# A change to a kernel

A Trainium2 kernel in raw Bass. Each change is traced through the code before it is run; then its result is given, and at the end why.

## The inputs

From the reference program:

~~~python
kernel_name = 'mk_decoder_preln_d1_seqx_r8_a13c59'
~~~

The reference program's inputs, by name, type and shape:

~~~text
x: float32 [4, 256, 256]
itok_BxS_13_99985: int32 [4, 256]
ctx_2048: float32 [4, 256, 256]
L0_attn_wq_codes: float32 [256, 2048]
L0_attn_wq_scales: float32 [8, 2048]
L0_attn_bq: float32 [2048]
L0_attn_wk_codes: float32 [256, 2048]
L0_attn_wk_scales: float32 [8, 2048]
L0_attn_bk: float32 [2048]
L0_attn_wv_codes: float32 [256, 2048]
L0_attn_wv_scales: float32 [8, 2048]
L0_attn_bv: float32 [2048]
L0_attn_wo_codes: float32 [2048, 256]
L0_attn_wo_scales: float32 [64, 256]
L0_attn_bo: float32 [256]
L0_ffn_router_w: float32 [32, 256]
L0_ffn_bias: float32 [32]
L0_ffn_w_gate: float32 [32, 256, 128]
L0_ffn_w_up: float32 [32, 256, 128]
L0_ffn_w_down: float32 [32, 128, 256]
L0_ffn_sw_gate: float32 [256, 128]
L0_ffn_sw_up: float32 [256, 128]
L0_ffn_sw_down: float32 [128, 256]
~~~

## The kernel

This version passes the check below. Parts that the changes do not touch are left out, as marked.

~~~python
from contextlib import ExitStack
import concourse.bass as bass
from concourse import mybir
F32 = mybir.dt.float32
F32R = mybir.dt.float32r
F16 = mybir.dt.float16
BF16 = mybir.dt.bfloat16
U32 = mybir.dt.uint32
I32 = mybir.dt.int32
ALU = mybir.AluOpType
ACT = mybir.ActivationFunctionType
AX = mybir.AxisListType
P = 128
T = 1024
D = 256
NT = T // P
KT = D // P
B, S = 4, 256
H, HD = 16, 128
FEAT = H * HD
QB = 32
G = H // 2
PAIRS = 2 * B
SCALE = float(HD) ** -0.5
EPS = 1e-5
NROUTE = 4
VOCAB = 12500
HALF = 512
NH = T // HALF
HT = NT // NH
SEGS = T // NH // P + NROUTE - 1
WAIT_ROWS, WAIT_COPY = 6, 10
WAIT_LAST, WAIT_RANKS = 6, 7
PARTS = 4
NSEG = NH * SEGS
NE, TOPK, FI = 32, 4, 128
SLOTS = 128
TILES = (T * TOPK + NE * (SLOTS - 1)) // SLOTS + 1
STEPS = 8
USED, LAST = TILES - 1, STEPS - 1
TRIPS = TILES // STEPS
PACK = 4
AHEAD_FROM = 3 * STEPS
RING_AT = {6: 2, 10: 3, 14: 4, 18: 5}
AHEAD_AT = {j: n for n, j in enumerate((7, 8, 9, 11, 12, 13, 15, 16, 17, 19))}
ROWS = T * TOPK // SLOTS
ROW_TRIPS = ROWS // STEPS
LAST_AT, NEED_AT = 20, 22
SUM_FROM = ROWS + 3
HOT = NT // 2
assert TRIPS * STEPS == TILES == 64 and STEPS == 2 * PACK
CH = TOPK * NT
EW = 3 * D
Q, K, V, W = 0, 1, 2, 3
H0, VC, H1, WC = 0, 1, 2, 3
def wait(eng, sem, value):
    if isinstance(value, int) and value <= 0:
        return
    eng.wait_ge(sem, value)
def apart(eng):
    eng.nop(nofuse=True)
LAST_SUMS = [(0, 0), (0, 1), (1, 0), (1, 1), (0, 2), (0, 3), (1, 2), (1, 3)]
LAST_ORDER = [(0, 0), (0, 1), (1, 0), (1, 1), (0, 2), (0, 3), (1, 2), (1, 3)]
def slot_tiles(first, last):
    if last:
        return [[("qk", Q, 1, 0), ("w", W, 0, 0)],
                [("qk", K, 1, 0), ("w", W, 0, 1)],
                [("qk", Q, 1, 1), ("v", V, 0, 0)],
                [("v", V, 0, 1), None],
                [("qk", K, 1, 1), ("v", V, 0, 2)],
                [("v", V, 0, 3), None],
                [None, ("w", W, 1, 0)],
                [("w", W, 1, 1), ("w", W, 0, 2), ("w", W, 0, 3), ("w", W, 1, 2), ("w", W, 1, 3)]]
    s = [[("qk", Q, 1, 0), ("w", W, 0, 0)],
         [("qk", K, 1, 0), ("w", W, 0, 1)],
         [("qk", Q, 1, 1), ("v", V, 0, 0)],
         [("v", V, 0, 1), ("w", W, 0, 2)],
         [("v", V, 0, 2), ("qk", K, 1, 1)],
         [("v", V, 0, 3), ("w", W, 0, 3)],
         [("next", Q, 0, 0), ("next", K, 0, 0)],
         [("next", Q, 0, 1), ("next", K, 0, 1)]]
    def tile(t):
        if first and t[0] == "w":
            return ("ctx", None, 0, t[3])
        return t
    return [[tile(t) for t in slot] for slot in s]
PREP_SLOTS = {1: H0, 5: VC, 6: H1, 7: WC}
FIRST_PREP_SLOTS = {3: H0, 5: VC, 6: H1, 7: WC}
WARM, WARM_AGAIN = 20, 7
TURN, ATTEND = 2, 3
DRAIN = ATTEND
PRO_TILES = [("next", Q, 0, 0), ("next", K, 0, 0), ("next", Q, 0, 1), ("next", K, 0, 1)]
class Plan:
    def __init__(self, g):
        self.g = g
        self.first = isinstance(g, int) and g == 0
        self.last = isinstance(g, int) and g == G - 1
        self.slots = slot_tiles(self.first, self.last)
        n = 0
        self.tiles = []
        start = 4 + 16 * g
        for i, slot in enumerate(self.slots):
            for place, t in enumerate(slot):
                if t is not None:
                    self.tiles.append((i, t, start + n, n, place))
                    n += 1
    def pair_of(self, i):
        if self.last and 0 <= i < PAIRS:
            return LAST_ORDER[i]
        return i % PAIRS // B, i % B
    def of_slot(self, i, place):
        if i < 0:
            return [] if self.first else [(("prev", K, 0, 1), None, 1, False)]
        return [(t, number, pos, t[0] == "w" and t[2] == 1) for s, t, number, pos, at in self.tiles if s == i and at == place]
    def pair(self, i):
        return self.g * PAIRS + i
    def qk_count(self, t):
# ... lines 118 to 158 left out
def decoder_layer(nc, a, out):
    ctx = ExitStack()
    with ctx:
        def sb(name, shape, dt=F32):
            return ctx.enter_context(nc.sbuf_tensor(name, shape, dt))
        def sem(name):
            return ctx.enter_context(nc.semaphore(name))
# ... lines 166 to 189 left out
        dest = sb("dest", [P, NT], I32)
# ... lines 191 to 196 left out
        before = sb("before", [P, P], BF16)
# ... lines 198 to 266 left out
        sel = later("sel", [P, NT, NE])
        top = later("top", [P, NT, 8])
        topi = later("topi", [P, NT, 8], U32)
        chosen = later("chosen", [P, 2, TOPK, HOT], F16)
        two = later("two", [P, 2, NE, 2, HOT], F16)
        member = later("member", [P, 2, NE, HOT], BF16)
        before_e = later("before_e", [P, NE])
        place = later("place", [P, 2, NE, HOT], F16)
        placed = later("placed", [P, 2, NE, TOPK * HOT], F16)
        sum_16 = later("sum_16", [P, 2, NE // 2, TOPK * HOT], F16)
        sum_8 = later("sum_8", [P, 2, NE // 4, TOPK * HOT], F16)
        slot_i = later("slot_i", [P, CH], I32)
        part_i = later("part_i", [P, 2, CH], I32)
        part_h = later("part_h", [P, 2, CH], F16)
        in_tile = later("in_tile", [P, ROWS, CH], F16)
        in_slot = later("in_slot", [P, SLOTS, CH], F16)
        over = later("over", [P, NE, NT])
        tiles_e = later("tiles_e", [P, NE])
        end_e = later("end_e", [P, NE])
        short = later("short", [P, NE])
        past = later("past", [TILES, NE])
        skipped = later("skipped", [TILES, NE])
        of_tile = later("of_tile", [TILES, 2])
        row_of = later("row_of", [TILES, 2])
        xT_all = nc.alloc_sbuf_tensor_at("xT_all", [P, KT, (ROWS + 1) * SLOTS], F32, offset=rows_at)
        rows_end = rows_at + KT * (ROWS + 1) * SLOTS * 4
        assert cursor[0] <= rows_end
        cursor[0] = rows_end
        score_at = cursor[0]
        score = later("score", [P, NT, NE])
        hot = later("hot", [P, 2, NE, TOPK, HOT], F16)
        work = later("work", [P, NE, TOPK, HOT])
        slot_f = later("slot_f", [P, CH])
        extra_e = later("extra_e", [P, NE])
        extra = later("extra", [P, CH])
        y_f = later("y_f", [P, 2, TOPK, HOT])
        gain = later("gain", [P, NT, TOPK])
        ordered, factor = tab[:, :, 0:TOPK], tab[:, :, TOPK:]
        unsorted = later("unsorted", [P, NT, 8])
        y_slot = later("y_slot", [P, NT, TOPK], I32)
        y_kt = later("y_kt", [P, TOPK, NT])
        last_of = later("last_of", [TOPK * NT, 1])
        need_f = later("need_f", [1, TOPK])
        need = later("need", [1, TOPK], I32)
        same = later("same", [P, NT, TOPK, TOPK])
        gsum = later("gsum", [P, NT])
        source = later("source", [P, ROWS], I32)
        column_of = later("column_of", [1, TILES], I32)
        offset_of = later("offset_of", [1, TILES], I32)
        xT = later("xT", [P, 4, KT, SLOTS])
        ysb = later("ysb", [P, STEPS, D])
        xg = x_in
        shared = prob[:, :, :, :].rearrange("p a q k -> p (a q k)").rearrange("p (t d) -> p t d", t=NT)
        gact = x_in[:, 0:2, :]
        gm = prob[:, 0:2, :, :].rearrange("p a q k -> p a (q k)")[:, :, 0:D]
        gu_hi = pT_hi[:, 0, :, :]
        gu_lo = pT_hi[:, 1, :, :]
        OUT_PAIRS = [slice(t, t + 2) for t in range(0, NT, 2)]
        zeros = sb("zeros", [1, P], BF16)
        tok_id = sb("tok_id", [P, CH], F16)
        d_x = [sem(f"d_x{half}") for half in range(2)]
        d_b, d_bo, d_tok, d_cw = sem("d_b"), sem("d_bo"), sem("d_tok"), sem("d_cw")
        d_w = [sem(f"d_w{c}") for c in range(4)]
        d_out = sem("d_out")
        p_const = sem("p_const")
        p_kind = sem("p_kind")
        p_own, p_bounds, p_dest, p_seg, p_root = sem("p_own"), sem("p_bounds"), sem("p_dest"), sem("p_seg"), sem("p_root")
        t_rank, v_rank, v_sorted = sem("t_rank"), sem("v_rank"), sem("v_sorted")
        d_xs = [sem(f"d_xs{half}") for half in range(NH)]
        d_xa = [sem(f"d_xa{t}") for t in range(NT)]
        d_x2, d_xt = sem("d_x2"), sem("d_xt")
        a_copy, t_turn, t_tab = sem("a_copy"), sem("t_turn"), sem("t_tab")
        p_rows = sem("p_rows")
        p_many = sem("p_many")
        p_wm, p_q = sem("p_wm"), sem("p_q")
        a_wh = sem("a_wh")
        p_wl = sem("p_wl")
        v_ln = sem("v_ln")
        a_sd = sem("a_sd")
        t_ln, a_ln, v_lnlo = sem("t_ln"), sem("a_ln"), sem("v_lnlo")
        t_b, v_b = sem("t_b"), sem("v_b")
        t_sc = sem("t_sc")
        v_max = sem("v_max")
        a_exp = sem("a_exp")
        v_ri, v_p = sem("v_ri"), sem("v_p")
        t_pT, a_pT, v_pT = sem("t_pT"), sem("a_pT"), sem("v_pT")
        t_o, a_o, v_o = sem("t_o"), sem("a_o"), sem("v_o")
        t_j = sem("t_j")
        a_qk, v_qk = sem("a_qk"), sem("v_qk")
        a_v, v_v = sem("a_v"), sem("v_v")
        v_w = sem("v_w")
        a_c, v_c = sem("a_c"), sem("v_c")
        t_z, a_z = sem("t_z"), sem("a_z")
        v_t = sem("v_t")
        a_g, v_g = sem("a_g"), sem("v_g")
        t_y, v_y = sem("t_y"), sem("v_y")
        d_r, d_sw, d_h = sem("d_r"), sem("d_sw"), sem("d_h")
        d_m = sem("d_m")
        t_rw, v_rw = sem("t_rw"), sem("v_rw")
        a_hf, v_hf = sem("a_hf"), sem("v_hf")
        t_r, a_r, v_r = sem("t_r"), sem("a_r"), sem("v_r")
        t_gu, a_s, v_h = sem("t_gu"), sem("a_s"), sem("v_h")
        t_hT, a_hT, t_dn = sem("t_hT"), sem("a_hT"), sem("t_dn")
        v_sh, y_out = sem("v_sh"), sem("y_out")
        t_x, v_x = sem("t_x"), sem("v_x")
        d_g = [sem(f"d_g{u}") for u in range(STEPS)]
        d_y = [sem(f"d_y{u}") for u in range(STEPS)]
        d_spare = sem("d_spare")
        d_yg = [[sem(f"d_yg{t}_{k}") for k in range(TOPK)] for t in range(NT)]
        v_own = sem("v_own")
        v_cmb = sem("v_cmb")
        a_sh, a_row, v_slot, y_done = sem("a_sh"), sem("a_row"), sem("v_slot"), sem("y_done")
        S_SORTED, S_TAB, S_LAST, S_MOST, S_NEED = 1, 2, 3, 4, 5
        bX, bG, bH, bY = bank[0:2], bank[2:4], bank[4:6], bank[6:8]
        SH = NT
        DEEP = ROWS
        def gate_bank(j):
            return bG[j % 2] if j < DEEP else bank[(j + 2) % 4]
        def ring(j):
            return j % 2 if j < DEEP else j % 4
        def used_by(j):
            return SH + (j - 2 if j < DEEP + 2 else j - 4) + 1
        def shared_bank(n):
            return bank[2 + n % 3][:, 0:2 * FI]
        xs_dram = nc.dram_tensor("xs_dram", (T, D), F32, kind="Internal").ap()
        x2_dram = nc.dram_tensor("x2_dram", (T, D + 2 * TOPK), F32, kind="Internal").ap()
        h_dram = nc.dram_tensor("h_dram", (T, D), F32, kind="Internal").ap()
        y_dram = nc.dram_tensor("y_dram", (TILES * SLOTS, D), F32, kind="Internal").ap()
        x_rows = a["x"].rearrange("b s d -> (b s) d").rearrange("(t p) d -> p t d", p=P)
        out_rows = out.rearrange("b s d -> (b s) d").rearrange("(t p) d -> p t d", p=P)
        codes = [a[f"w{n}_codes"].rearrange("(p t) n -> p t n", p=P) for n in "qkv"]
        scales = [a[f"w{n}_scales"] for n in "qkv"]
        wo_codes = a["wo_codes"].rearrange("(h p) n -> p h n", p=P)
        def load_chunk(eng, c, g, parts=(Q, K), what=("codes", "scales")):
            def spread(rows):
                times = P // rows.shape[0]
                return rows.unsqueeze(1).to_broadcast([rows.shape[0], times, rows.shape[1]])
            if c in (H0, H1):
                col = g * (2 * HD) + (0 if c == H0 else HD)
                for m in parts:
                    j = (Q, K).index(m)
                    if "codes" in what:
                        eng.dma_start(st_c[c][:, KT * j:KT * j + KT, :], codes[m][:, :, bass.ds(col, HD)]).then_inc(d_w[c], 16)
                    if "scales" in what:
                        eng.dma_start(st_s[c][:, j, :], spread(scales[m][:, bass.ds(col, HD)])).then_inc(d_w[c], 16)
            elif c == VC:
                col = g * (2 * HD)
                dst_c = st_c[c][:, :, :].rearrange("p (t n) e -> p t (n e)", t=KT)
                dst_s = st_s[c][:, 0:2, :].rearrange("p n e -> p (n e)")
                eng.dma_start(dst_c, codes[V][:, :, bass.ds(col, 2 * HD)]).then_inc(d_w[c], 16)
                eng.dma_start(dst_s, spread(scales[V][:, bass.ds(col, 2 * HD)])).then_inc(d_w[c], 16)
            else:
                dst_c = st_c[c][:, :, :].rearrange("p (h n) e -> p h (n e)", h=2)
                dst_s = st_s[c][:, :, :].rearrange("p (h n) e -> p h (n e)", h=2)
                eng.dma_start(dst_c, wo_codes[:, bass.ds(g * 2, 2), :]).then_inc(d_w[c], 16)
                for hp in range(2):
                    eng.dma_start(dst_s[:, hp, :],
                                  spread(a["wo_scales"][bass.ds(g * 8 + hp * 4, 4), :])).then_inc(d_w[c], 16)
        DMAS = {H0: 4, VC: 2, H1: 4, WC: 3}
        LN_KINDS = [(n, half) for n in range(3) for half in range(NH)]
        POWER = [(1, 1), (2, 1)]
        BY_POOL = (2, 0)
        def ln_steps(n, half):
            return 2 * HT + 1 + (0 if (n, half) == BY_POOL else (4 if (n, half) in POWER else 5) + HT)
        def ln_done(n, half):
            return sum(ln_steps(*kind) for kind in LN_KINDS[:LN_KINDS.index((n, half)) + 1])
        def ln_start(n, half):
            return ln_done(n, half) - ln_steps(n, half)
        def ln_ready(eng, n, half, count):
            if (n, half) == BY_POOL:
                eng.wait_ge(p_rows, count)
            else:
                eng.wait_ge(v_ln, ln_done(n, half) - HT + count)
        def ln_root(pool, n, half):
            pool.wait_ge(v_ln, ln_start(n, half) + 2 * HT + 1)
            hs = slice(half * HT, (half + 1) * HT)
            pool.tensor_tensor(rstd[:, hs], var[:, hs], minus_half[:, hs], ALU.pow).then_inc(p_root, 1)
        R_MEMBER, R_PLACED = 1, 3
# ... lines 445 to 451 stand in the diff
        TURN_AT = bank[4:6]
        def y_at(n):
            return ENDS[half_of(n)][n % SEGS % 2][:, 0:D]
        def half_of(n):
            return n // SEGS
        def word(n):
            return n + n // SEGS
        PIECES = 16
        block = ctx.enter_context(nc.Block())
        @block.sync
        def _(sp):
            def load_x(eng, half):
                ts = slice(half * HT, (half + 1) * HT)
                eng.dma_start(x_in[:, ts, :], x_rows[:, ts, :]).then_inc(d_x[half], 16)
            load_x(sp, 0)
            load_chunk(sp, H0, 0, (Q, K), ("codes",))
            sp.wait_ge(d_x[0], 16)
            load_x(sp, 1)
            load_chunk(sp, H1, 0)
            load_chunk(sp, VC, 0)
            sp.dma_start(cw[:, :, :, :], a["ctx"].rearrange("e (t p) d -> p e t d", p=P)).then_inc(d_cw, 16)
            for c, n in ((H0, 1), (H1, 2), (VC, 3)):
                sp.wait_ge(p_wl, n)
                load_chunk(sp, c, 1)
            load_chunk(sp, WC, 0)
            sp.dma_start(bo_b[:, :], a["bo"].unsqueeze(0).to_broadcast([P, D])).then_inc(d_bo, 16)
            sp.dma_start(tok[:, :], a["tok"].rearrange("b s -> (b s)").rearrange("(t p) -> p t", p=P),
                         allow_slow_non_contiguous=True).then_inc(d_tok, 16)
            sp.dma_start(rw_rows[:, :], a["router_w"]).then_inc(d_r, 16)
            sp.dma_start(rb[:, :], a["bias"].unsqueeze(0).to_broadcast([P, NE])).then_inc(d_r, 16)
            sp.dma_start(sgu[:, :, 0, :], a["sw_gate"].rearrange("(t p) i -> p t i", p=P)).then_inc(d_sw, 16)
            sp.dma_start(sgu[:, :, 1, :], a["sw_up"].rearrange("(t p) i -> p t i", p=P)).then_inc(d_sw, 16)
            sp.dma_start(sdn[:, :], a["sw_down"]).then_inc(d_sw, 16)
            def reload(g, chunks):
                for c in chunks:
                    sp.wait_ge(p_wl, g * 4 + 3 + {H0: 1, VC: 2, H1: 3, WC: 4}[c])
                    load_chunk(sp, c, g + (1 if c == WC else 2))
            reload(0, (H0, VC, H1, WC))
            with sp.Fori(1, G - 2) as g:
                reload(g, (H0, VC, H1, WC))
            reload(G - 2, (WC,))
            spare = y_dram.rearrange("(n r) d -> n r d", r=T)
            for n in range(TILES * SLOTS // T):
                sp.dma_start(spare[n], a["x"].rearrange("b s d -> (b s) d")).then_inc(d_spare, 16)
            for half in range(NH):
                sp.wait_ge(d_xs[half], 16 * HT)
                for t in range(half * HT, (half + 1) * HT):
                    sp.dma_start(x_acc[:, t, :], xs_dram.rearrange("(t p) d -> t p d", p=P)[t]).then_inc(d_xa[t], 16)
            sp.wait_ge(v_w, 4 * G + 1)
            sp.wait_ge(p_seg, 1)
            EB = NE // 4
            for q in range(4):
                es = slice(q * EB, (q + 1) * EB)
                gate = a["w_gate"][es, :, :].rearrange("e (t p) i -> p e t i", p=P)
                up = a["w_up"][es, :, :].rearrange("e (t p) i -> p e t i", p=P)
                down = a["w_down"][es, :, :].rearrange("e p d -> p e d")
                gu = moe_w[:, es, 0:2 * D].rearrange("p e (t m) -> p e t m", t=KT)
                for t in range(KT):
                    sp.dma_start(gu[:, :, t, 0:FI], gate[:, :, t, :]).then_inc(d_m, 16)
                    sp.dma_start(gu[:, :, t, FI:2 * FI], up[:, :, t, :]).then_inc(d_m, 16)
                sp.dma_start(moe_w[:, es, 2 * D:EW], down).then_inc(d_m, 16)
            for half in range(2):
                ts = slice(half * HT, (half + 1) * HT)
                ln_ready(sp, 2, half, HT)
                sp.dma_start(h_dram.rearrange("(t p) d -> p t d", p=P)[:, ts, :], h_row[:, ts, :]).then_inc(d_h, 16)
            sp.wait_ge(d_spare, 16 * (TILES * SLOTS // T))
            for u in range(STEPS):
                sp.sem_inc(d_y[u], 16)
# ... lines 520 to 523 left out
            def store(it, last=False):
                first = isinstance(it, int) and it == 0
                for u in range(LAST if last else STEPS):
                    if isinstance(it, int) and it == 1 and u == 6:
                        sp.wait_ge(v_slot, S_TAB)
                        sp.wait_ge(v_sh, NT)
                        sp.dma_start(x2_dram.rearrange("(t p) d -> p t d", p=P), x_all[:, :, :]).then_inc(d_x2, 16)
                    sp.wait_ge(y_out, it * STEPS + u + 1)
                    sp.dma_start(y_dram[bass.ds((it * STEPS + u) * SLOTS, SLOTS), :], ysb[:, u, :]).then_inc(d_y[u], 16)
# ... lines 533 to 547 left out
        def _(pool):
# ... lines 549 to 618 left out
            def places():
# ... lines 620 to 632 left out
                for half in range(NH):
                    hs = slice(half * HT, (half + 1) * HT)
                    ins = pool.tensor_scalar(dest[:, hs], spot_1[:, hs], float(half * HALF), None, ALU.add)
# ... lines 636 to 639 left out
                for half in range(NH):
                    ins = pool.tensor_tensor(passed[:, half, :, :], bounds[:, half, :].unsqueeze(1).to_broadcast([P, n, n]),
                                             sorted_b[:, half, :].unsqueeze(2).to_broadcast([P, n, n]), ALU.subtract)
                own(ins)
                own(pool.tensor_scalar(passed[:, :, :, :], passed[:, :, :, :], 0.0, None, ALU.is_ge))
                over = passed[:, :, :, :].rearrange("p h i (g r) -> p (h i) g r", g=2)
                own(pool.tensor_tensor(passed_2[:, :, :], over[:, :, :, 1], over[:, :, :, 2], ALU.add))
                own(pool.tensor_tensor(passed_3[:, :, :], passed_2[:, :, :], over[:, :, :, 3], ALU.add))
                counts = passed_3[:, :, :].rearrange("p (h i) g -> p h i g", h=NH)
                pool.tensor_scalar(seg_expert[:, :, :], counts[:, :, :, 1], float(KT * D), None, ALU.mult)
                own(pool.tensor_tensor(tile_of[:, :, :], counts[:, :, :, 0], tile_base[:, :, :], ALU.add))
                pool.tensor_scalar(seg_copy[:, :, :], tile_of[:, :, :], float(2 * KT * P), None, ALU.mult)
                pool.tensor_scalar(seg_row[:, :, :], tile_of[:, :, :], float(D + 2 * TOPK), None, ALU.mult)
                own(pool.tensor_scalar(slot_of[:, :, :], counts[:, :, :, 0], float(P), tile_no[:, 0:1], ALU.mult, ALU.add))
                pool.tensor_tensor(past_low[:, :, :], slot_of[:, :, 0:SEGS], sorted_b[:, :, 0:SEGS], ALU.add)
                own(pool.tensor_tensor(past_high[:, :, :], slot_of[:, :, 0:SEGS], sorted_b[:, :, 1:], ALU.add))
                pool.tensor_scalar(past_low[:, :, :], past_low[:, :, :], 0.0, None, ALU.is_ge)
                own(pool.tensor_scalar(past_high[:, :, :], past_high[:, :, :], 0.0, None, ALU.is_lt))
                pool.tensor_tensor(seg_mask[:, :, :], past_low[:, :, :], past_high[:, :, :], ALU.mult).then_inc(p_seg, 1)
            def scatter(half):
                pool.wait_ge(p_dest, 1)
                for t in range(half * HT, (half + 1) * HT):
                    if t % 2 == 0:
                        pool.wait_ge(v_w, Plan(G - 1).w_done_count(t // 2, True))
                    pool.indirect_dma_start(out=xs_dram, out_offset=bass.IndirectOffsetOnAxis(ap=dest[:, t:t + 1], axis=0),
                                            in_=x_acc[:, t, :], in_offset=None).then_inc(d_xs[half], 16)
            def constants():
                pool.iota(steps_of[:, :], pattern=[[SLOTS, NT]], base=0, channel_multiplier=0,
                          allow_small_or_imprecise_dtypes=True).then_inc(p_const, 1)
                pool.iota(tile_no[:, :], pattern=[[0, 1]], base=0, channel_multiplier=1,
                          allow_small_or_imprecise_dtypes=True).then_inc(p_const, 1)
                pool.iota(tile_at[:, :], pattern=[[0, 1]], base=0, channel_multiplier=SLOTS,
                          allow_small_or_imprecise_dtypes=True).then_inc(p_const, 1)
                pool.memset(ones_f[:, :], 1.0).then_inc(p_const, 1)
                pool.iota(tok_id[:, :].rearrange("p (h k t) -> p h k t", h=2, k=TOPK), pattern=[[P * HOT, 2], [0, TOPK], [P, HOT]],
                          base=-T, channel_multiplier=1, allow_small_or_imprecise_dtypes=True).then_inc(p_const, 1)
                pool.memset(ones[:, :], 1.0).then_inc(p_const, 1)
                pool.wait_ge(p_const, 9)
                pool.affine_select(out=before[:, :], in_=ones[:, :], compare_op=ALU.is_gt, fill=0.0,
                                   base=0, pattern=[[1, P]], channel_multiplier=-1).then_inc(p_const, 1)
            def body(pl):
                g = pl.g
                if pl.last:
                    places()
                for c in ((WC,) if pl.last else (H0, VC, H1, WC)):
                    ahead = 0 if c == WC else 1
                    prep(c, pl.weights(c, ahead), (g + ahead) * (16 * DMAS[c]) + 16 * DMAS[c], H0 if pl.last else c)
                    if pl.first and c == H0:
                        add_bias()
                    if pl.first and c == WC:
                        constants()
                        kinds()
                if pl.last:
                    scatter(0)
                    segments()
            for g in range(G):
                body(Plan(g))
            scatter(1)
            ln_root(pool, 1, 1)
            for n in range(PIECES):
                wait(pool, t_z, min(n + 1, NSEG))
                some = SLOTS // PIECES
                pool.iota(iota_s[:, n * some:(n + 1) * some, :], pattern=[[1, some], [0, CH]], base=n * some, channel_multiplier=0,
                          allow_small_or_imprecise_dtypes=True).then_inc(p_many, 1)
                if n == SEGS + 1:
                    ln_pool(pool, 2, 0)
            ln_root(pool, 2, 1)
            pool.wait_ge(d_h, 32)
# ... lines 708 to 719 stand in the diff
            apart(pool)
            needed = [pool.value_load(need[0:1, k:k + 1], min_val=1, max_val=TILES) for k in range(TOPK)]
            pool.wait_ge(d_xt, 16 * NT)
            own(pool.tensor_scalar(y_slot[:, :, :], ordered, -1.0, None, ALU.mult))
            for n, (t, k) in enumerate(gather_order):
                if k == 2:
                    pool.wait_ge(t_x, ROWS)
                if k == 3:
# ... lines 728 to 733 stand in the diff
        def ln_vector(dve, n, half, src):
            base = ln_start(n, half)
            tiles = range(half * HT, (half + 1) * HT)
            hs = slice(half * HT, (half + 1) * HT)
            def statistics(some=tiles):
                for t in some:
                    if n == 1:
                        dve.wait_ge(d_xa[t], 16)
                    dve.bn_stats(bn[:, t, :], src[:, t, :]).then_inc(v_ln, 1)
            def variances():
                for i, t in enumerate(tiles):
                    dve.wait_ge(v_ln, base + i + 1)
                    dve.bn_aggr(mv[:, t, :], bn[:, t, :]).then_inc(v_ln, 1)
                dve.wait_ge(v_ln, base + 2 * HT)
                dve.tensor_scalar(var[:, hs], mv[:, hs, 1], EPS, None, ALU.add).then_inc(v_ln, 1)
            def reciprocals():
                k = base + 2 * HT + 1
                if (n, half) in POWER:
                    dve.wait_ge(p_root, POWER.index((n, half)) + 1)
                else:
                    dve.wait_ge(a_sd, 2 * n + half + 1)
                    k += 1
                    dve.reciprocal(rstd[:, hs], sd[:, hs]).then_inc(v_ln, 1)
                    dve.wait_ge(v_ln, k)
                dve.tensor_tensor(nt1[:, hs], rstd[:, hs], rstd[:, hs], ALU.mult).then_inc(v_ln, 1)
                dve.wait_ge(v_ln, k + 1)
                dve.tensor_tensor(nt1[:, hs], nt1[:, hs], var[:, hs], ALU.mult).then_inc(v_ln, 1)
                dve.wait_ge(v_ln, k + 2)
                dve.tensor_scalar(nt1[:, hs], nt1[:, hs], -0.5, 1.5, ALU.mult, ALU.add).then_inc(v_ln, 1)
                dve.wait_ge(v_ln, k + 3)
                dve.tensor_tensor(rstd[:, hs], rstd[:, hs], nt1[:, hs], ALU.mult).then_inc(v_ln, 1)
                dve.wait_ge(v_ln, k + 4)
            def rows(some=tiles):
                for t in some:
                    o, i = h_row[:, t, :], src[:, t, :]
                    if n == 0:
                        o, i = o.rearrange("p (k c) -> p k c", k=KT), i.rearrange("p (c k) -> p k c", k=KT)
                    dve.tensor_scalar(o, i, mv[:, t, 0:1], rstd[:, t:t + 1],
                                      ALU.subtract, ALU.mult).then_inc(v_ln, 1)
            return statistics, variances, reciprocals, rows
        def ln_scalar(act, n, half):
            act.wait_ge(v_ln, ln_start(n, half) + 2 * HT + 1)
            hs = slice(half * HT, (half + 1) * HT)
            act.activation(sd[:, hs], var[:, hs], ACT.Sqrt).then_inc(a_sd, 1)
        def fetch_table(act, function, at=0):
            act.activation(table[:, at:at + 1], zeros[:, 0:1], function)
        def ln_tensor(pe, n, half, banks):
            for kt in range(KT):
                for i in range(HT):
                    t = half * HT + i
                    ln_ready(pe, n, half, i + 1)
                    mm = pe.transpose(banks[kt][:, i * P:i * P + P], h_row[:, t, kt * P:kt * P + P], ident[:, :])
                mm.then_inc(t_ln, 1)
        def ln_high(act, n, half, banks):
            for kt in range(KT):
                act.wait_ge(t_ln, 4 * n + 2 * half + kt + 1)
                if n == 0:
                    act.copy(hT_hi[:, kt, half * HALF:(half + 1) * HALF], banks[kt][:, :]).then_inc(a_ln, 1)
                else:
                    act.copy(hT_tiles[:, half * HT:(half + 1) * HT, 0, kt, :],
                             banks[kt][:, :].rearrange("p (t s) -> p t s", t=HT)).then_inc(a_ln, 1)
        def ln_low(dve, n, half, banks):
            sl = slice(half * HALF, (half + 1) * HALF)
            for kt in range(KT):
                dve.wait_ge(a_ln, 4 * n + 2 * half + kt + 1)
                if n == 0:
                    dve.tensor_tensor(hT_lo[:, kt, sl], banks[kt][:, :], hT_hi[:, kt, sl], ALU.subtract).then_inc(v_lnlo, 1)
# ... lines 801 to 806 left out
        def _(pe):
# ... lines 808 to 958 left out
            def kind_part(c, n, kt):
                e = pe.snap(at[word(n) % STEPS], min_val=0, max_val=(NROUTE - 1) * KT * D)
                return c[:, :, :, :].rearrange("p e k d -> p (e k d)")[:, bass.ds(e + kt * D, D)]
# ... lines 962 to 1010 left out
            def gate_up(o, e, xT_of):
                for kt in range(KT):
                    w = sgu[:, kt, :, :].rearrange("p a i -> p (a i)") if e is None else \
                        moe_w[:, :, :].rearrange("p e m -> p (e m)")[:, bass.ds(e + kt * 2 * FI, 2 * FI)]
# ... lines 1015 to 1018 left out
            def down(n, e):
                w = moe_w[:, :, :].rearrange("p e m -> p (e m)")[:, bass.ds(e + 2 * D, D)]
# ... lines 1021 to 1118 left out
            def row_turn(j, u, it):
                wait(pe, d_g[u], it * 16 + 16)
# ... lines 1121 to 1197 left out
        def _(act):
# ... lines 1199 to 1209 left out
            def proj_high(pl, t, number, pos):
# ... lines 1211 to 1227 left out
                act.activation(qk_hi[:, hp, m, n * HALF:(n + 1) * HALF], src[:, :], ACT.Identity,
                               bias=b_col[:, bass.ds(g_h + m * H, 1)]).then_inc(a_qk, 1)
# ... lines 1230 to 1249 left out
            def heads_high(pl, j):
# ... lines 1251 to 1256 left out
                act.activation(oT_hi[:, hp, b * S:(b + 1) * S], bO[j % 2][:, 0:S], ACT.Identity,
                               bias=b_col[:, bass.ds(head, 1)]).then_inc(a_o, 1)
# ... lines 1259 to 1298 left out
            def segment_copy(n):
# ... lines 1300 to 1304 left out
                act.copy(h_seg[:, n % 2, :], hT_tiles[:, :, :, :, :].rearrange("p t l k s -> p (t l k s)")[:, bass.ds(at, 2 * KT * P)]).then_inc(a_copy, 1)
# ... lines 1306 to 1415 left out
        def _(dve):
# ... lines 1417 to 1430 left out
            def proj_low(pl, t, number, pos, final=False):
# ... lines 1432 to 1448 left out
                else:
                    wait(dve, a_qk, pos + 1 if pl is None else pl.qk_count(t))
                    g_h = 0 if pl is None else (pl.g + (1 if kind == "next" else 0)) * 2 + hp
                    dve.scalar_tensor_tensor(out=qk_lo[:, hp, m, n * HALF:(n + 1) * HALF], in0=src[:, :],
                                             scalar=b_col[:, bass.ds(g_h + m * H, 1)],
# ... lines 1454 to 1477 left out
            def heads_low(pl, j):
# ... lines 1479 to 1481 left out
                dve.scalar_tensor_tensor(out=oT_lo[:, hp, b * S:(b + 1) * S], in0=bO[j % 2][:, 0:S],
                                         scalar=b_col[:, bass.ds(head, 1)], in1=oT_hi[:, hp, b * S:(b + 1) * S],
# ... lines 1484 to 1538 left out
            def routed_sum(n):
# ... lines 1540 to 1542 left out
                here = x_all[:, :, :].rearrange("p t d -> p (t d)")[:, bass.ds(row, D)]
# ... lines 1544 to 1708 left out
            def tile_copy(j, u, rows):
                wait(dve, a_row, rows)
                wait(dve, t_gu, used_by(j))
                dve.tensor_copy(xT[:, ring(j), :, :],
                                xT_all[:, :, bass.ds(row_of_tile(j), SLOTS)]).then_inc(v_x, 1)
# ... lines 1714 to 1717 left out
                                      ALU.mult))
            def gain_sum(half):
                hs = slice(half * HT, (half + 1) * HT)
                own(dve.tensor_reduce(gain[:, hs, :].rearrange("p t k -> p k t"), work[:, :, :, :].rearrange("p e k t -> p k t e"),
                                      AX.X, ALU.add))
            def gain_scale():
                own(dve.tensor_reduce(gsum[:, :], gain[:, :, :], AX.X, ALU.add))
                own(dve.tensor_scalar(gsum[:, :], gsum[:, :], 1e-20, None, ALU.add))
                own(dve.reciprocal(gsum[:, :], gsum[:, :]))
                own(dve.tensor_tensor(gain[:, :, :], gain[:, :, :], gsum[:, :].unsqueeze(2).to_broadcast([P, NT, TOPK]), ALU.mult))
            def gain_placed():
                own(dve.tensor_tensor(same[:, :, :, :], ordered.unsqueeze(3).to_broadcast([P, NT, TOPK, TOPK]),
                                      unsorted[:, :, 0:TOPK].unsqueeze(2).to_broadcast([P, NT, TOPK, TOPK]), ALU.is_equal))
                own(dve.tensor_tensor(same[:, :, :, :], same[:, :, :, :],
                                      gain[:, :, :].unsqueeze(2).to_broadcast([P, NT, TOPK, TOPK]), ALU.mult))
            def gain_order():
                dve.tensor_scalar(y_kt[:, :, :].rearrange("p k t -> p t k"), ordered, -1.0, None, ALU.mult).then_inc(v_slot, 1)
                dve.tensor_reduce(factor, same[:, :, :, :], AX.X, ALU.add).then_inc(v_slot, 1)
            def extra_of():
                own(dve.tensor_tensor_scan(extra_e[:, 1:NE], ones_f[:, 1:NE], short[:, 0:NE - 1], 0.0, ALU.mult, ALU.add))
            def extra_work(half, ks):
                own(dve.tensor_tensor(work[:, :, ks, :], hot[:, half, :, ks, :],
                                      extra_e[:, :].unsqueeze(2).unsqueeze(3).to_broadcast([P, NE, TOPK // 2, HOT]), ALU.mult))
            def extra_sum(half, ks):
                own(dve.tensor_reduce(extra[:, :].rearrange("p (h k t) -> p h k t", h=2, k=TOPK)[:, half, ks, :],
                                      work[:, :, ks, :].rearrange("p e k t -> p k t e"), AX.X, ALU.add))
            def slots():
                own(dve.scalar_tensor_tensor(out=y_f[:, :, :, :].rearrange("p h k t -> p (h k t)"), in0=slot_f[:, :],
                                             scalar=float(T * TOPK // 2), in1=extra[:, :], op0=ALU.add, op1=ALU.add))
                for half in range(2):
                    ins = dve.tensor_scalar(unsorted[:, half * HT:(half + 1) * HT, 0:TOPK],
                                            y_f[:, half, :, :].rearrange("p k t -> p t k"), -1.0, None, ALU.mult)
                own(ins)
            def order(first):
                for t in range(first, first + HT):
                    ins = dve.max(tab[:, t, :], unsorted[:, t, :])
                own(ins)
            def last_slots():
                dve.wait_ge(t_tab, 1)
                dve.tensor_reduce(last_of[:, :], bX[0][0:TOPK * NT, D:D + P], AX.X, ALU.max).then_inc(v_slot, 1)
            def tiles_needed():
                dve.wait_ge(t_tab, 2)
                dve.tensor_reduce(need_f[:, :], bX[0][0:1, D:D + TOPK * NT].rearrange("p (k t) -> p k t", k=TOPK),
                                  AX.X, ALU.max).then_inc(v_slot, 1)
                dve.wait_ge(v_slot, S_MOST)
                own(dve.tensor_copy(need[:, :], need_f[:, :]))
                own(dve.tensor_scalar(need[:, :], need[:, :], 7, None, ALU.logical_shift_right))
                dve.tensor_scalar(need[:, :], need[:, :], 1, None, ALU.add).then_inc(v_slot, 1)
            def add_shared(t):
                dve.wait_ge(a_sh, t + 1)
                dve.tensor_tensor(x_acc[:, t, :], shared[:, t, :], x_acc[:, t, :], ALU.add).then_inc(v_sh, 1)
            def trip(it, rows, last, beside, behind={}):
                steps = LAST if last else STEPS
                for u in range(steps):
                    j = it * STEPS + u
                    if j in RING_AT:
                        load_rows(RING_AT[j], RING_AT[j] % 2 * PACK)
                    if j in AHEAD_AT:
                        load_ahead(AHEAD_AT[j])
                    if u < steps - 1 or not last:
                        tile_copy(j + 1, u + 1, j + 2 if u < rows else ROWS)
                    for work_beside in beside.get(u, ()):
                        work_beside()
                    product(j, j + SH)
                    for work_behind in behind.get(u, ()):
                        work_behind()
            def weighted_sum(n):
                t, k = gather_order[n]
                if n == 0:
                    dve.wait_ge(v_sh, NT)
                    dve.wait_ge(d_xt, 16 * NT)
                dve.wait_ge(d_yg[t][k], 16)
                wait(dve, v_cmb, n - NT + 1)
                dve.scalar_tensor_tensor(out=x_acc[:, t, :], in0=home(k)[:, t, :], scalar=factor[:, t, k:k + 1],
                                         in1=x_acc[:, t, :], op0=ALU.mult, op1=ALU.add).then_inc(v_cmb, 1)
            extra_of()
            load_rows(0, 0)
            load_rows(1, PACK)
            dve.wait_ge(t_gu, SH)
            tile_copy(0, 0, 1)
            pairs = [(half, slice(k, k + 2)) for half in range(2) for k in (0, 2)]
            trip(0, STEPS, False, {u: (lambda u=u: (extra_sum if u % 2 else extra_work)(*pairs[u // 2]),) for u in range(STEPS)},
                 {u: (lambda u=u: add_shared(u - 2),) for u in range(2, STEPS)})
            trip(1, STEPS, False, {0: (lambda: gain_work(0),), 1: (lambda: gain_sum(0),), 2: (lambda: gain_work(1),),
                                   3: (lambda: gain_sum(1),), 4: (gain_scale,), 5: (slots,), 6: (lambda: order(0),), 7: (gain_placed,)},
                 {4: (lambda: add_shared(6),), 5: (lambda: add_shared(7),), 6: (lambda: order(HT),), 7: (gain_order,)})
            trip(2, STEPS, False, {LAST_AT % STEPS: (last_slots,), NEED_AT % STEPS: (tiles_needed,)})
            trip(ROW_TRIPS - 1, STEPS - 1, False, {})
            tile_copy(DEEP + 1, 0, ROWS)
            tile_copy(DEEP + 2, 0, ROWS)
            for j in range(DEEP, USED):
                if j + 3 < USED:
                    tile_copy(j + 3, 0, ROWS)
                product(j, j + SH)
                if j >= SUM_FROM:
                    weighted_sum(j - SUM_FROM)
            for n in range(USED - SUM_FROM, len(gather_order)):
                weighted_sum(n)
_INS = {"x": "x", "tok": "itok_BxS_13_99985", "ctx": "ctx_2048",
        **{n: f"L0_attn_{n}" for n in ("wq_codes", "wq_scales", "bq", "wk_codes", "wk_scales", "bk",
                                       "wv_codes", "wv_scales", "bv", "wo_codes", "wo_scales", "bo")},
        **{n: f"L0_ffn_{n}" for n in ("router_w", "bias", "w_gate", "w_up", "w_down",
                                      "sw_gate", "sw_up", "sw_down")}}
def kernel(**inputs):
    import numpy as _np
    import concourse.bacc as _bacc
    from concourse import mybir as _mybir
    from concourse.bass_utils import run_bass_kernel_spmd as _run
    nc = _bacc.Bacc("TRN2", target_bir_lowering=False, num_devices=1)
    arrays, args = {}, {}
    for short, name in _INS.items():
        arr = _np.ascontiguousarray(inputs[name])
        arrays[f"in_{short}"] = arr
        args[short] = nc.dram_tensor(f"in_{short}", arr.shape, _mybir.dt.from_np(arr.dtype), kind="ExternalInput").ap()
    out = nc.dram_tensor("out_0", (B, S, D), _mybir.dt.float32, kind="ExternalOutput").ap()
    decoder_layer(nc, args, out)
    r = _run(nc, [arrays], core_ids=[0])
    return r.results[0]["out_0"]
~~~

## The check

Each version is built for the chip and then run in the instruction-level simulator with its race detector on. The run must end, and the outputs must be finite and agree with the reference within bounds. A version can fail by a data race, a semaphore race, a deadlock, NaN or inf, wrong values, a read of memory that it has not written, or a refusal by the build. The simulator fills memory that was never written with NaN and refuses most reads of bytes that still belong to an earlier tile. The race detector takes semaphore waits and drains, with what follows from them, as order. Queue order serves between TensorE's matmuls and transposes, except in the row-tile case below; on another engine it does not order a compute instruction's write after an earlier compute instruction's read, whatever the distance. It also counts as data races, when nothing orders them, two engines on one PSUM bank and 32-partition quadrant, reads included; two matmuls from different row tiles of one tiling mode into one bank and quadrant; and two Pool instructions in which different Q7 cores both read or both write the same 16 partitions, the cores being counted from each operand's start partition. A wait on an engine's compute instruction covers its earlier compute instructions. Most reads of SBUF or PSUM bytes last written under another tensor's name are refused, padding included.

## Change 1, to the kernel above

~~~diff
--- before.py
+++ after.py
@@ -445,7 +445,7 @@
         R_SOURCE, R_TILE, R_TABLE = R_PLACED + PARTS, R_PLACED + PARTS + 1, R_PLACED + PARTS + 2
         gather_order = [(t, k) for k in range(TOPK) for t in range(NT)]
         summed = {t: gather_order.index((t, TOPK - 1)) + 1 for t in range(NT)}
-        FIRST_BESIDE = 32
+        FIRST_BESIDE, FLIGHT = 32, 2
         def home(k):
             return yg[1][:, 1] if k == 0 else yg[0][:, 1] if k == 1 else yg[0][:, 0] if k == 2 else yg[1][:, 0]
         Z_AT = bank[2:4]
@@ -708,12 +708,15 @@
             pool.wait_ge(v_r, R_SOURCE)
             for n in range(ROWS):
                 wait(pool, t_x, n - min(STEPS, 4 + n // 6) + 1)
+                if n >= FLIGHT:
+                    pool.wait_ge(d_g[(n - FLIGHT) % STEPS], ((n - FLIGHT) // STEPS + 1) * 16)
                 pool.indirect_dma_start(out=xg[:, n % STEPS, :], out_offset=None, in_=h_dram,
                                         in_offset=bass.IndirectOffsetOnAxis(ap=source[:, n:n + 1], axis=0),
                                         bounds_check=T - 1, oob_is_err=False).then_inc(d_g[n % STEPS], 16)
             pool.wait_ge(d_x2, 16)
             for t in range(NT):
                 pool.wait_ge(t_gu, SH + ROWS - STEPS - 2 + t)
+                wait(pool, d_xt, (t - FLIGHT + 1) * 16)
                 pool.indirect_dma_start(out=x_all[:, t, :], out_offset=None, in_=x2_dram,
                                         in_offset=bass.IndirectOffsetOnAxis(ap=dest[:, t:t + 1], axis=0)).then_inc(d_xt, 16)
             pool.wait_ge(v_slot, S_NEED)
@@ -728,6 +731,9 @@
                     pool.wait_ge(v_sh, NT)
                 pool.wait_ge(t_gu, SH + min(USED, FIRST_BESIDE + n * 15 // 16))
                 pool.wait_ge(y_done, needed[k])
+                if n >= FLIGHT:
+                    t_old, k_old = gather_order[n - FLIGHT]
+                    pool.wait_ge(d_yg[t_old][k_old], 16)
                 apart(pool)
                 pool.indirect_dma_start(out=home(k)[:, t, :], out_offset=None, in_=y_dram,
                                         in_offset=bass.IndirectOffsetOnAxis(ap=y_slot[:, t, k:k + 1], axis=0)).then_inc(d_yg[t][k], 16)
~~~

### Trace

1. Hunks in order.
 - Hunk 1 adds the constant `FLIGHT = 2`.
 - Hunk 2 adds, in the gather of `xg` rows (`ROWS` = 1024·4/128 = 32), a Pool wait on `d_g[(n-2) % 8]`.
 - Hunk 3 adds, in the gather of `x_all` tiles (NT = 8), a Pool wait on `d_xt` for `(t-1)*16`.
 - Hunk 4 adds, in the gather of `y_dram` rows (32 pairs), a Pool wait on `d_yg[t_old][k_old]` for 16.
 - No buffer, bank, shape or operand changes.

2. Hunk 1: does the new name clash? `FIRST_BESIDE` keeps 32 and `t_gu` waits still read it. `FLIGHT` appears only in the added lines. No bytes are involved.

3. Hunk 2 by number. At n=0 and 1 there is no wait. At n=2 the wait is `d_g[0]` ≥ 16, raised by gather 0. At n=9 it is `d_g[7]` ≥ 16, from gather 7. At n=10 it is `d_g[0]` ≥ 32, from gathers 0 and 8. At n=31 it is `d_g[5]` ≥ 64, from gathers 5, 13, 21 and 29.

4. Can two gathers on one `d_g[u]` be in flight together and mix their counts? Gather 8 would need gather 0 incomplete. The Pool queue passed `d_g[0]` ≥ 16 at n=2, before issuing gather 8, so gather 0 is complete. At n=10 only gather 8 can still be adding to `d_g[0]`. The threshold equals everything issued so far on that semaphore, and one meaning remains.

5. Can hunk 2 stall? The gather waited for was issued two turns earlier on the same queue, and its own preceding `t_x` wait had already passed. A DMA takes no further wait after issue, so its 16 arrive. PE's `row_turn` wait, `d_g[u]` ≥ `it * 16 + 16`, only reads the semaphore. No cycle forms from the added line.

6. Hunk 3 by number. `wait(pool, d_xt, (t - FLIGHT + 1) * 16)` and the helper's `value <= 0` return give: t=0, −16, skipped; t=1, 0, skipped; t=2, 16; t=3, 32; t=5, 64; t=7, 96. All eight gathers end in `.then_inc(d_xt, 16)` on the one semaphore `d_xt = sem("d_xt")`.

7. What is outstanding at the t=2 wait? Gathers 0 and 1 have both been issued, and nothing has waited on gather 0's completion. The intervening line is `pool.wait_ge(t_gu, SH + ROWS - STEPS - 2 + t)`, which for t=1 is 31 and for t=2 is 32: TensorE progress, not related to `d_xt`. So 32 increments are pending and the wait asks for 16.

8. Do the two gathers complete in order, so that 16 must mean gather 0? The Trainium skill's "DMA: Bandwidth & Descriptors" says each of the 16 engines posts its own +1, that nothing orders DMAs across engines, and that with two DMAs in flight on one semaphore a partial threshold can be filled by the later one's early completions. Ten counts from gather 0 and six from gather 1 satisfy the wait. Different increments can meet it.

9. Does the passing code contain a partial threshold on `d_xt`? Its waits are `pool.wait_ge(d_xt, 16 * NT)` and `dve.wait_ge(d_xt, 16 * NT)`, both 128, the whole sum, which has only one way to be met. Elsewhere per-item waits use per-item semaphores: `d_g`, `d_y`, `d_xa`, `d_yg`. At t=7 the wait of 96 still leaves gathers 5 and 6 able to trade counts, so the ambiguity persists through every nonzero wait.

10. Does the ambiguous wait damage data? Each gather writes its own `x_all[:, t, :]`, and consumers wait for the full 128. Values and data order stay protected; the fault is in what the semaphore wait means.

11. Hunk 4. `gather_order` runs t within k. At n=2 the wait is `d_yg[0][0]` ≥ 16; at n=10, pair (0,1), `d_yg[0][1]`; at n=31, pair (5,3), `d_yg[5][3]`. Each semaphore has one DMA and one threshold of 16. The gathers waited for were issued two turns before, after their `y_done` and `t_gu` waits. Delay cannot close a loop through them, because an issued gather completes by itself.

12. Weighing: hunks 2 and 4 hold, with exact counts on their semaphores. Hunk 3 puts thresholds of 16 to 96 on one semaphore with two gathers in flight, which the check's semaphore rule covers directly. The ambiguity exists in the program's structure on any schedule, first at t=2. The forecast is a semaphore race; the remaining doubt is whether the detector treats Pool-issued gathers as completing in order.

Verdict before the run: it fails with a semaphore race (chance of passing: 17 in 100).

### Result

The version failed with a semaphore race.

~~~text
SemaphoreRace: Pool (I-1085) waits for semaphore $132 d_xt >= 16, which can be met by Pool (I-1077) (incremented it to 16) and also by Pool (I-1081) (incremented it to 32): on hardware the wait may pass after either.
~~~

## Trying a fix

Steps 7 and 8 found it: I-1077 and I-1081 are the gathers of t=0 and t=1, and I-1085 is the `d_xt` >= 16 wait at t=2. Each threshold must count every gather issued, so the wait belongs at even t with `t * 16`.

~~~diff
--- before.py
+++ after.py
@@ -717,5 +717,6 @@
             for t in range(NT):
                 pool.wait_ge(t_gu, SH + ROWS - STEPS - 2 + t)
-                wait(pool, d_xt, (t - FLIGHT + 1) * 16)
+                if t % FLIGHT == 0:
+                    wait(pool, d_xt, t * 16)
                 pool.indirect_dma_start(out=x_all[:, t, :], out_offset=None, in_=x2_dram,
                                         in_offset=bass.IndirectOffsetOnAxis(ap=dest[:, t:t + 1], axis=0)).then_inc(d_xt, 16)
~~~

Waits of 32, 64 and 96 at t=2, 4 and 6 each equal all increments issued so far, and later gathers are ordered after them. At most two gathers stay in flight, and gather t still follows the completion of t-2. The final 128 is unchanged. The waits need only DMAs already issued, so no cycle arises. A second fault in the `d_g` or `d_yg` waits could still show, but their counts are exact. Chance of passing: 91 in 100.

The patched version passed the check.

The run confirms that the thresholds 32, 64 and 96 pass; the patched version was not run on a chip. The patch cures the fault and keeps at most two gathers in flight, but it adds more order than that window needs: gather 2 now also waits for gather 1, so the overlap across a pair's boundary is given up. The try's "must" holds for this one semaphore with both gathers in flight; a semaphore per flight slot would let gather 2 wait for gather 0 alone. The printed lines show no other such partial threshold.

## Why change 1 failed

The rule that decides the case: a threshold on a semaphore that several DMAs raise must be met in one way only. An increment that it does not count has to be ordered after the wait, or after the increments that it counts. The check lists a semaphore race as a failure.

Before the change, the printed waits on `d_xt` asked for `16 * NT`, the full total, which leaves no increment uncounted.

On a chip the wait could pass early, so the limit of two gathers in flight would not hold. The printed data appears safe: each gather writes its own slice, and the printed waits before `weighted_sum` and `y_slot` still ask for the full 128.

The trace in hindsight. The forecast was right, and steps 7 and 8 decided it. Recounted, the thresholds 16, 32, 64 and 96 for t = 2, 3, 5 and 7 hold, as do those of hunks 2 and 4. The result settles the doubt in step 12 for this wait: the detector does not treat the increments of these two gathers on `d_xt` as landing in order. The patched version keeps the waits of hunks 2 and 4 and passes, which supports steps 4, 5 and 11, though no run tested either hunk alone. Step 9 calls `d_g` and `d_y` per-item semaphores, but each has one semaphore per slot of eight, raised by several DMAs in turn. Steps 9 and 10 rest on the printed waits and consumers; those in left-out lines stay unseen.

To carry over. When a change adds a wait on a semaphore shared by several DMAs, check that every increment its threshold leaves out is ordered after the wait, or after the increments that it counts. Where DMAs in flight together break that, count everything issued so far, or use a semaphore per flight slot.
